# A change to a kernel

A Trainium2 kernel in raw Bass. Each change is traced through the code before it is run; then its result is given, and at the end why.

## The inputs

The reference program's inputs, by name, type and shape:

~~~text
L0_attn_hidden_states: float32 [2, 1024, 512]
L0_attn_qkv_w: float32 [12288, 512]
L0_attn_out_w: float32 [512, 4096]
L0_attn_gate_w: float32 [4096, 512]
L0_attn_norm_w: float32 [4096]
L0_ffn_gate_t: int32 [1792, 512]
L0_ffn_up_t: int32 [1792, 512]
L0_ffn_down_t: int32 [512, 1792]
L0_ffn_gate_s: float32 [1792]
L0_ffn_up_s: float32 [1792]
L0_ffn_down_s: float32 [512]
~~~

## The kernel

This version passes the check below. Parts that the changes do not touch are left out, as marked.

~~~python
from contextlib import ExitStack
import concourse.bass as bass
from concourse import mybir
from concourse.alu_op_type import AluOpType as ALU
P = 128
BATCH, SEQ, HID = 2, 1024, 512
TOK = BATCH * SEQ
HEADS, HD = 32, 128
FF = 1792
LN_EPS = 1e-5
RMS_EPS = 1e-5
SEG = 512
NSEG = TOK // SEG
SEGS_PER_BATCH = SEQ // SEG
CH = SEG // P
TILES = TOK // P
HT = HID // P
PAIRS = HEADS // 2
STEPS = PAIRS * NSEG
KK, QQ, VV, GG = range(4)
TAB_D, TAB_Q, TAB_K, TAB_B = 0, 2 * P, 4 * P, 4 * P + 2
TAB = 4 * P + 4
FG = FF // (2 * P)
FSTEPS = FG * NSEG
GU_INTS = 2 * FF * HID
# ... lines 26 to 34 left out
def wait(eng, sem, value):
    if isinstance(value, int) and value <= 0:
        return
    eng.wait_ge(sem, value)
def states_before(a, odd):
    return 7 * a + (1 if odd else 0)
def sandwich_kernel(nc, x, w_attn, w_out, norm_w, tables, w_ints, ffn_scales, down_s, out):
    ctx = ExitStack()
    with ctx:
        def sem(name):
            return ctx.enter_context(nc.semaphore(name))
        def sb(name, shape, dt=F32, scope=ctx):
            return scope.enter_context(nc.sbuf_tensor(name, shape, dt))
# ... lines 48 to 62 stand in the diff
        part_max = sb("part_max", [P, 1])
        all_max = sb("all_max", [P, 1])
        wide = sb("wide", [P, 1], I32)
        def bank(name):
            return ctx.enter_context(nc.psum_tensor(name, [P, SEG], F32))
        proj_ps = [bank("proj_ps0"), bank("proj_ps1")]
        kt_at = [bank("kt_at0"), bank("kt_at1")]
        sc_st = [bank("sc_st0"), bank("sc_st1")]
        yp = [bank("yp0"), bank("yp1")]
        ln1_ring = kt_at + sc_st + yp
        x_in = [sem(f"x_in{s}") for s in range(NSEG)]
        raw_in = [sem("raw_in0"), sem("raw_in1")]
        table_in, ow_in, norm_in = sem("table_in"), sem("ow_in"), sem("norm_in")
        const_done = sem("const_done")
# ... lines 77 to 82 stand in the diff
        xlo_done = sem("xlo_done")
        y_cleared = sem("y_cleared")
        ss_cleared = sem("ss_cleared")
        whi_done, wlo_done = sem("whi_done"), sem("wlo_done")
        ow_scaled, owhi_done, owlo_done = sem("ow_scaled"), sem("owhi_done"), sem("owlo_done")
        table_ready = sem("table_ready")
        proj_done = sem("proj_done")
# ... lines 90 to 100 left out
        state_done = sem("state_done")
        gated_done = sem("gated_done")
        yacc_done = sem("yacc_done")
        qd_done = sem("qd_done")
        ss_done = sem("ss_done")
        glo_done = sem("glo_done")
# ... lines 107 to 110 left out
        part_done = sem("part_done")
# ... lines 112 to 123 stand in the diff
        hid_done = sem("hid_done")
        hhi_done, hlo_done = sem("hhi_done"), sem("hlo_done")
        down_done = sem("down_done")
        y2_cleared = sem("y2_cleared")
        y2acc_done = sem("y2acc_done")
        final_done = sem("final_done")
        out_sent = sem("out_sent")
        two = ExitStack()
# ... lines 132 to 143 left out
        g = sb("g", [P, 2, SEG], scope=two)
        v = sb("v", [P, CH, 2, HD], scope=two)
        kd = sb("kd", [P, 2, CH, HD], scope=two)
        pd = sb("pd", [P, 2, CH, P], scope=two)
        state = sb("state", [P, 2, CH, HD], scope=two)
# ... lines 149 to 168 stand in the diff
        three.close()
        ffn_ps = [proj_ps[0], proj_ps[1], kt_at[0], kt_at[1]]
        w_ffn = w_ints[0:GU_INTS].rearrange("(g p t u r f) -> g p t u r f", p=P, t=2, u=2, r=HT, f=P)
        w_down = w_ints[GU_INTS:].rearrange("(g p f n) -> g p f n", p=P, f=2, n=HID)
        w_blocks = w_ints.rearrange("(c p n) -> c p n", p=P, n=HID)
        x_tiles = x.rearrange("(s t p) h -> s p t h", t=CH, p=P)
        out_tiles = out.rearrange("(s t p) h -> s p t h", t=CH, p=P)
        block = ctx.enter_context(nc.Block())
        def tokens(seg):
# ... lines 178 to 183 stand in the diff
                wait(sp, wlo_done, 4 * p + kind - 1)
                sp.dma_start(raw[:, kind % 2], w_attn[p, kind]).then_inc(raw_in[kind % 2], 16)
            def pair_tables(p):
                wait(sp, table_ready, p)
                sp.dma_start(table_stage[:, :], tables[p]).then_inc(table_in, 16)
            def pair_out_weights(p):
# ... lines 190 to 203 stand in the diff
                attn_weights(p, KK)
                attn_weights(p, QQ)
                pair_tables(p)
# ... lines 207 to 228 stand in the diff
                sp.wait_ge(final_done, CH * (s + 1))
                sp.dma_start(out_tiles[s], y[:, s * CH:(s + 1) * CH]).then_inc(out_sent, 16)
            sp.wait_ge(out_sent, 16 * NSEG)
        @block.gpsimd
        def _(pool):
# ... lines 234 to 241 left out
            def attention(a, seg):
                for h in range(2):
                    pool.wait_ge(silu_done, 6 * a + 3 + h)
                    wait(pool, attn_done, 2 * a + h - 1)
                    decay = table[:, TAB_Q + h * P:TAB_Q + (h + 1) * P]
                    pool.tensor_tensor(qd[:, h].rearrange("p (c n) -> p c n", c=CH),
                                       q[:, h].rearrange("p (c n) -> p c n", c=CH),
                                       decay.unsqueeze(1).to_broadcast([P, CH, P]),
                                       ALU.mult).then_inc(qd_done, 1)
                for h in range(2):
                    pool.wait_ge(sq_done, 2 * a + h + 1)
                    wait(pool, ss_done, 2 * a + h)
                    pool.tensor_tensor(sumsq[:, tokens(seg)], sumsq[:, tokens(seg)], sq[:, h],
                                       ALU.add).then_inc(ss_done, 1)
                for h in range(2):
                    pool.wait_ge(ghi_done, 2 * a + h + 1)
                    pool.tensor_tensor(g_lo[:, h], g[:, h], g_hi[:, h].bitcast(F32),
                                       ALU.subtract).then_inc(glo_done, 1)
# ... lines 260 to 263 left out
            pool.memset(ones[:, :], 1.0).then_inc(const_done, 1)
# ... lines 265 to 270 stand in the diff
            split_out_lo(0)
            with pool.Fori(0, PAIRS - 1) as i:
                for j in range(NSEG):
# ... lines 274 to 276 left out
                    attention(a, (1 + j) % NSEG)
                    if j == 1:
                        for kind in range(4):
# ... lines 280 to 316 stand in the diff
                               ACT.Copy).then_inc(xhi_done, 1)
            def split_hi(p, kind, n):
                act.wait_ge(raw_in[kind % 2], 32 * p + 16 * (kind // 2) + 16)
                if n is not None:
                    act.wait_ge(proj_done, 8 * n + (2, 4, 6, 8)[kind])
                act.activation(w_hi[:, kind], raw[:, kind % 2], ACT.Copy).then_inc(whi_done, 1)
# ... lines 323 to 350 left out
            def square(a, h):
                act.wait_ge(attn_done, 2 * a + h + 1)
                wait(act, ss_done, 2 * a + h - 1)
                act.activation(sq[:, h], kt_at[h][:, :], ACT.Square).then_inc(sq_done, 1)
            def gated_hi(a, h):
# ... lines 356 to 362 stand in the diff
                    k_decay(a, h)
                    if n is not None:
                        sigmoid(n, h)
# ... lines 366 to 401 stand in the diff
                for j in range(NSEG):
# ... lines 403 to 407 left out
                    step(a, a + 1, table_count=i + 2 if j == 3 else None,
                         split=i + 1 if j == 1 else None, out_split=i + 1 if j == 3 else None)
            step(0, 1, table_count=1, out_split=0)
            with act.Fori(0, CHECK_PAIRS) as i:
# ... lines 412 to 429 stand in the diff
                act.activation(hid[:, t], ffn_ps[2 * t][:, :], ACT.Sigmoid,
                               scale=fs[:, t:t + 1]).then_inc(fsig_done, 1)
            def hidden_hi(m, par, t):
                act.wait_ge(hid_done, 2 * m + t + 1)
                wait(act, down_done, 4 * (m - 1))
                act.activation(h_hi[:, par, t], hid[:, t], ACT.Copy).then_inc(hhi_done, 1)
            def ffn_step(m, par, scales=None, split=None, down=None):
                if scales is not None:
                    act.wait_ge(fs_ready, scales)
                if down is not None:
                    down_split_hi(down, m - 1)
                for t in range(2):
                    ffn_sigmoid(m, t)
# ... lines 443 to 502 stand in the diff
                                  x_hi[:, :, chunk(t)].bitcast(F32), ALU.subtract).then_inc(xlo_done, 1)
            def next_table(a, p):
                wait(dve, kd_done, 2 * a)
                wait(dve, qd_done, 2 * a)
# ... lines 507 to 539 left out
            def gate(a, h):
                dve.wait_ge(sq_done, 2 * a + h + 1)
                dve.wait_ge(sig_done, 8 * a + 7 + h)
                dve.tensor_tensor(g[:, h], kt_at[h][:, :], g[:, h], ALU.mult).then_inc(gated_done, 1)
            def add_out(a, seg, t):
# ... lines 545 to 551 stand in the diff
                for h in range(2):
                    decay_scores(a, h)
                    if n is not None:
# ... lines 555 to 586 stand in the diff
                dve.tensor_reduce(block_max[:, j:j + 1], check[:, :], AX.X, ALU.max,
# ... lines 588 to 591 left out
            def four_steps(i, checks):
                for j in range(NSEG):
                    a = 4 * i + 1 + j
                    step(a, (1 + j) % NSEG, a + 1, pair=i + 1 if j == 3 else None)
# ... lines 596 to 602 stand in the diff
            dve.wait_ge(max_done, WIDTH_CHECKS)
# ... lines 604 to 624 stand in the diff
                                         ALU.mult, ALU.mult).then_inc(fgate_done, 1)
                dve.wait_ge(fproj_done, 4 * m + 2 * t + 2)
# ... lines 627 to 714 stand in the diff
                terms = []
# ... lines 716 to 725 left out
            def transpose_x(t, src, psum, count):
                pe.wait_ge(normed, count)
                for h in range(HT):
                    last = pe.transpose(psum[:, chunk(h)], src[:, chunk(h)], ident[:, :])
                last.then_inc(xt_done, 1)
# ... lines 731 to 782 left out
            def project_out(a, t, new_pair=None):
                if t == 0:
                    pe.wait_ge(glo_done, 2 * a + 2)
                    if new_pair is not None:
                        pe.wait_ge(owlo_done, new_pair + 1)
                wait(pe, yacc_done, 4 * a + t - 1)
                split_product(yp[t % 2][:, :],
# ... lines 790 to 801 stand in the diff
                next_unit(1)
                contributions(a, odd, 0)
                contributions(a, odd, 1)
                next_unit(2)
# ... lines 806 to 813 stand in the diff
                next_unit(7)
                project_out(a, 2)
                project_out(a, 3)
# ... lines 817 to 825 left out
            pe.wait_ge(xlo_done, TILES)
            step(0, 0, 1, pair_a=0)
            with pe.Fori(0, PAIRS - 1) as i:
                for j in range(NSEG):
# ... lines 830 to 838 stand in the diff
                    pe.wait_ge(flo_done, 2 * new_group + t + 1)
                wait(pe, hid_done, 2 * (m - 1) + t + 1)
                split_product(ffn_ps[u][:, :],
                              [(f_hi[:, t, up, r], f_lo[:, t, up, r]) for r in range(HT)],
# ... lines 843 to 856 left out
            def ffn_step(narrow, m, seg, d, par, new_group=None, down_group=None):
                for t in range(2):
                    if m is not None:
                        ffn_unit(narrow, m, seg, 2 * t, new_group)
                        ffn_unit(narrow, m, seg, 2 * t + 1, new_group)
# ... lines 862 to 899 stand in the diff
                ffn_half(False)
# ... lines 901 to 929 left out
    w_ffn = gu.transpose(1, 5, 2, 0, 4, 3)
    w_down = np.asarray(L0_ffn_down_t).reshape(HID, FG, 2, P).transpose(1, 3, 2, 0)
    scales = np.stack([np.asarray(L0_ffn_gate_s), np.asarray(L0_ffn_up_s)]).reshape(2, FG, 2, P)
# ... lines 933 to 947 left out
~~~

## The check

Each version is built for the chip and then run in the instruction-level simulator with its race detector on. The run must end, and the outputs must be finite and agree with the reference within bounds. A version can fail by a data race, a semaphore race, a deadlock, NaN or inf, wrong values, a read of memory that it has not written, or a refusal by the build. The simulator fills memory that was never written with NaN and refuses most reads of bytes that still belong to an earlier tile.

## Change 1, to the kernel above

~~~diff
--- before.py
+++ after.py
@@ -48,15 +48,14 @@
         x_hi = sb("x_hi", [P, HT, TOK], F32R)
         x_lo = sb("x_lo", [P, HT, TOK], F32R)
         y = sb("y", [P, TILES, HID])
-        sumsq = sb("sumsq", [P, TOK])
-        sq = sb("sq", [P, 2, SEG])
         ident = sb("ident", [P, P])
         ones = sb("ones", [P, 1])
-        stats = sb("stats", [P, CH, 6])
-        meanvar = sb("meanvar", [P, CH, 2])
-        var_eps = sb("var_eps", [P, CH])
-        stdev = sb("stdev", [P, CH])
-        rstd = sb("rstd", [P, CH])
+        stats = sb("stats", [P, 4, CH, 6])
+        meanvar = sb("meanvar", [P, 4, CH, 2])
+        var_eps = sb("var_eps", [P, 4, CH])
+        stdev = sb("stdev", [P, 4, CH])
+        rstd = sb("rstd", [P, 4, CH])
+        shift = sb("shift", [P, 4, CH])
         rms_term = sb("rms_term", [P, TILES])
         block_max = sb("block_max", [P, CHECKS_PER_PAIR])
         ints_max = sb("ints_max", [P, CHECKS_PER_PAIR])
@@ -77,6 +76,7 @@
         ln_own = sem("ln_own")
         var_ready = sem("var_ready")
         sd_ready = sem("sd_ready")
+        scale_ready = sem("scale_ready")
         normed = sem("normed")
         xt_done = sem("xt_done")
         xhi_done = sem("xhi_done")
@@ -112,12 +112,14 @@
         all_max_done = sem("all_max_done")
         wide_ready = sem("wide_ready")
         ssum_done = sem("ssum_done")
-        xres_in = sem("xres_in")
+        rms_ready = sem("rms_ready")
+        xres_in = [sem("xres_in0"), sem("xres_in1")]
+        mid_added = sem("mid_added")
         ds_in = sem("ds_in")
         fraw_in, draw_in, fs_in = sem("fraw_in"), sem("draw_in"), sem("fs_in")
         fs_ready = sem("fs_ready")
-        fhi_done, flo_done = sem("fhi_done"), sem("flo_done")
-        dhi_done, dlo_done = sem("dhi_done"), sem("dlo_done")
+        fhi_done, fcv_done, flo_done = sem("fhi_done"), sem("fcv_done"), sem("flo_done")
+        dhi_done, dcv_done, dlo_done = sem("dhi_done"), sem("dcv_done"), sem("dlo_done")
         fproj_done = sem("fproj_done")
         fsig_done = sem("fsig_done")
         fgate_done = sem("fgate_done")
@@ -149,20 +151,22 @@
         g_hi = sb("g_hi", [P, 2, SEG], F32R, two)
         g_lo = sb("g_lo", [P, 2, SEG], F32R, two)
         check = sb("check", [P, HID], I32, two)
+        sq = sb("sq", [P, 2, SEG], scope=two)
+        sumsq = sb("sumsq", [P, TOK], scope=two)
         two.close()
         three = ExitStack()
-        xres = sb("xres", [P, CH, HID], scope=three)
+        xn = sb("xn", [P, CH, HID], scope=three)
         f_hi = sb("f_hi", [P, 2, 2, HT, P], F32R, three)
         f_lo = sb("f_lo", [P, 2, 2, HT, P], F32R, three)
         fraw = sb("fraw", [P, 2, 2, HT, P], I32, three)
         d_hi = sb("d_hi", [P, 2, HID], F32R, three)
         d_lo = sb("d_lo", [P, 2, HID], F32R, three)
+        xres = sb("xres", [P, 2, HID], scope=three)
         draw = sb("draw", [P, 2, HID], I32, three)
         fs_stage = sb("fs_stage", [P, 4], scope=three)
         fs = sb("fs", [P, 4], scope=three)
         ds = sb("ds", [P, HID], scope=three)
         y2 = sb("y2", [P, TILES, HID], scope=three)
-        xn = y2[:, TILES - CH:TILES]
         hid = sb("hid", [P, 2, SEG], scope=three)
         h_hi = sb("h_hi", [P, 2, 2, SEG], F32R, three)
         h_lo = sb("h_lo", [P, 2, 2, SEG], F32R, three)
@@ -178,6 +182,10 @@
             return slice(seg * SEG, (seg + 1) * SEG)
         def chunk(c):
             return slice(c * P, (c + 1) * P)
+        norm_a, norm_b = (4, 6, 8, 9), (5, 7, 10, 11)
+        norm_c = (12, 13, 14, 15)
+        def normed_count(number, t):
+            return CH * number + t + 1
         @block.sync
         def _(sp):
             def attn_weights(p, kind):
@@ -190,14 +198,14 @@
                 wait(sp, owlo_done, p)
                 sp.dma_start(ow[:, :, :], w_out[p]).then_inc(ow_in, 16)
                 sp.dma_start(nw[:, :], norm_w[p]).then_inc(norm_in, 16)
-            sp.dma_start(y[:, 0:CH], x_tiles[0]).then_inc(x_in[0], 16)
-            attn_weights(0, KK)
-            attn_weights(0, QQ)
-            sp.dma_start(y[:, CH:2 * CH], x_tiles[1]).then_inc(x_in[1], 16)
+            for s in range(NSEG):
+                sp.dma_start(y[:, s * CH:(s + 1) * CH], x_tiles[s]).then_inc(x_in[s], 16)
+                if s == 0:
+                    attn_weights(0, KK)
+                if s == 1:
+                    attn_weights(0, QQ)
             attn_weights(0, VV)
             attn_weights(0, GG)
-            sp.dma_start(y[:, 2 * CH:3 * CH], x_tiles[2]).then_inc(x_in[2], 16)
-            sp.dma_start(y[:, 3 * CH:4 * CH], x_tiles[3]).then_inc(x_in[3], 16)
             pair_tables(0)
             pair_out_weights(0)
             with sp.Fori(1, PAIRS) as p:
@@ -207,22 +215,31 @@
                 pair_out_weights(p)
                 attn_weights(p, VV)
                 attn_weights(p, GG)
-            sp.wait_ge(wlo_done, 4 * PAIRS)
-            sp.dma_start(xres[:, :, :], x_tiles[0]).then_inc(xres_in, 16)
+            def residual(tile):
+                wait(sp, mid_added, tile - 1)
+                sp.dma_start(xres[:, tile % 2], x_tiles[tile // CH, :, tile % CH])\
+                  .then_inc(xres_in[tile % 2], 16)
             def ffn_weights(n):
                 wait(sp, flo_done, 2 * n)
                 sp.dma_start(fraw[:, :, :, :, :], w_ffn[n]).then_inc(fraw_in, 16)
+                wait(sp, fs_ready, n)
+                sp.dma_start(fs_stage[:, :], ffn_scales[n]).then_inc(fs_in, 16)
                 wait(sp, dlo_done, n)
                 sp.dma_start(draw[:, :, :], w_down[n]).then_inc(draw_in, 16)
-                wait(sp, fs_ready, n)
-                sp.dma_start(fs_stage[:, :], ffn_scales[n]).then_inc(fs_in, 16)
+            sp.wait_ge(owlo_done, PAIRS)
+            for tile in range(CH):
+                residual(tile)
+            sp.wait_ge(proj_done, 8 * STEPS)
+            sp.dma_start(fraw[:, :, :, :, :], w_ffn[0]).then_inc(fraw_in, 16)
+            for tile in range(CH, 3 * CH):
+                residual(tile)
             sp.wait_ge(yacc_done, 4 * STEPS)
-            sp.wait_ge(ss_done, 2 * STEPS)
-            ffn_weights(0)
+            sp.wait_ge(ssum_done, NSEG)
+            sp.dma_start(fs_stage[:, :], ffn_scales[0]).then_inc(fs_in, 16)
+            sp.dma_start(draw[:, :, :], w_down[0]).then_inc(draw_in, 16)
             sp.dma_start(ds[:, :], down_s.partition_broadcast(P)).then_inc(ds_in, 16)
-            for s in range(1, NSEG):
-                sp.wait_ge(normed, TILES + 2 * CH * s - CH + 1)
-                sp.dma_start(xres[:, :, :], x_tiles[s]).then_inc(xres_in, 16)
+            for tile in range(3 * CH, TILES):
+                residual(tile)
             with sp.Fori(1, FG) as n:
                 ffn_weights(n)
             for s in range(NSEG):
@@ -265,6 +282,10 @@
             pool.memset(sumsq[:, :], 0.0).then_inc(ss_cleared, 1)
             for kind in range(4):
                 split_lo(0, kind)
+            for s in range(NSEG):
+                pool.wait_ge(xt_done, CH * (s + 1))
+                pool.memset(y[:, s * CH:(s + 1) * CH].rearrange("p t h -> p (t h)"), 0.0)\
+                    .then_inc(y_cleared, 1)
             pool.wait_ge(ss_cleared, 1)
             pool.wait_ge(table_ready, 1)
             attention(0, 0)
@@ -280,37 +301,72 @@
                             split_lo(i + 1, kind)
                     if j == 3:
                         split_out_lo(i + 1)
-            for j in range(NSEG - 1):
-                attention(STEPS - 3 + j, 1 + j)
+            def add_residual(s):
+                for t in range(CH):
+                    tile = s * CH + t
+                    pool.wait_ge(normed, normed_count(norm_a[s], t))
+                    pool.wait_ge(xres_in[tile % 2], 16 * (tile // 2 + 1))
+                    pool.tensor_tensor(y[:, tile], y[:, tile], xres[:, tile % 2],
+                                       ALU.add).then_inc(mid_added, 1)
             pool.wait_ge(part_done, 1)
             pool.partition_all_reduce(all_max[:, :], part_max[:, :], P,
                                       bass.bass_isa.ReduceOp.max).then_inc(all_max_done, 1)
+            for j in range(NSEG - 2):
+                attention(STEPS - 3 + j, 1 + j)
+                add_residual(j)
+            attention(STEPS - 1, NSEG - 1)
+            def ffn_split_lo(n, t):
+                pool.wait_ge(fcv_done, 2 * n + t + 1)
+                pool.tensor_tensor(f_lo[:, t], fraw[:, t].bitcast(F32), f_hi[:, t].bitcast(F32),
+                                   ALU.subtract).then_inc(flo_done, 1)
+            def down_split_lo(n):
+                pool.wait_ge(dcv_done, n + 1)
+                pool.tensor_tensor(d_lo[:, :, :], draw[:, :, :].bitcast(F32),
+                                   d_hi[:, :, :].bitcast(F32), ALU.subtract).then_inc(dlo_done, 1)
             def hidden(n, par):
                 for t in range(2):
                     pool.wait_ge(hhi_done, 2 * n + t + 1)
                     pool.tensor_tensor(h_lo[:, par, t], hid[:, t], h_hi[:, par, t].bitcast(F32),
                                        ALU.subtract).then_inc(hlo_done, 1)
+            for t in range(2):
+                ffn_split_lo(0, t)
+            add_residual(2)
+            down_split_lo(0)
             hidden(0, 0)
+            add_residual(3)
             hidden(1, 1)
+            pool.memset(y2[:, 2 * CH:].rearrange("p t h -> p (t h)"), 0.0).then_inc(y2_cleared, 1)
+            hidden(2, 0)
             with pool.Fori(0, FG - 1) as i:
                 for j in range(NSEG):
-                    hidden(4 * i + 2 + j, j % 2)
+                    hidden(4 * i + 3 + j, (1 + j) % 2)
+                    if j == 0:
+                        for t in range(2):
+                            ffn_split_lo(i + 1, t)
+                    if j == 2:
+                        down_split_lo(i + 1)
             def last_residual(s):
                 for t in range(CH):
                     tile = s * CH + t
-                    pool.wait_ge(normed, 3 * TILES + tile + 1)
+                    pool.wait_ge(normed, normed_count(norm_c[s], t))
                     pool.tensor_tensor(y[:, tile], y[:, tile], y2[:, tile],
                                        ALU.add).then_inc(final_done, 1)
-            hidden(FSTEPS - 2, 0)
             last_residual(0)
             hidden(FSTEPS - 1, 1)
             for s in range(1, NSEG):
                 last_residual(s)
         @block.scalar
         def _(act):
-            def square_root(count):
-                act.wait_ge(var_ready, count + 1)
-                act.activation(stdev[:, :], var_eps[:, :], ACT.Sqrt).then_inc(sd_ready, 1)
+            def square_root(number):
+                act.wait_ge(var_ready, number + 1)
+                act.activation(stdev[:, number % 4], var_eps[:, number % 4],
+                               ACT.Sqrt).then_inc(sd_ready, 1)
+            def normalise(src, dst, number):
+                act.wait_ge(scale_ready, number + 1)
+                for t in range(CH):
+                    act.activation(dst(t), src(t), ACT.Identity,
+                                   bias=shift[:, number % 4, t:t + 1],
+                                   scale=rstd[:, number % 4, t:t + 1]).then_inc(normed, 1)
             def x_hi_part(t, psum, count):
                 act.wait_ge(xt_done, count + 1)
                 act.activation(x_hi[:, :, chunk(t)], psum[:, :].rearrange("p (h n) -> p h n", h=HT),
@@ -356,7 +412,10 @@
                 act.wait_ge(gated_done, 2 * a + h + 1)
                 wait(act, yproj_done, 4 * a)
                 act.activation(g_hi[:, h], g[:, h], ACT.Copy).then_inc(ghi_done, 1)
-            def step(a, n, table_count=None, split=None, out_split=None):
+            def nothing():
+                pass
+            def step(a, n, table_count=None, split=None, out_split=None, after_q=nothing,
+                     after_gate=(nothing, nothing), after_v=nothing):
                 if table_count is not None:
                     act.wait_ge(table_ready, table_count)
                 for h in range(2):
@@ -366,36 +425,47 @@
                 if n is not None:
                     sigmoid(n, 2)
                     sigmoid(n, 3)
+                after_q()
                 square(a, 0)
                 square(a, 1)
                 if out_split is not None:
                     split_out_hi(out_split, a)
                 gated_hi(a, 0)
                 gated_hi(a, 1)
+                after_gate[0]()
                 if n is not None:
                     sigmoid(n, 4)
                     if split is not None:
                         split_hi(split, KK, n)
+                after_gate[1]()
+                if n is not None:
                     sigmoid(n, 5)
                     if split is not None:
                         split_hi(split, QQ, n)
+                after_v()
+                if n is not None:
                     sigmoid(n, 6)
                     if split is not None:
                         split_hi(split, VV, n)
                     sigmoid(n, 7)
                     if split is not None:
                         split_hi(split, GG, n)
+            def y_tile(s):
+                return lambda t: y[:, s * CH + t]
+            square_root(0)
+            normalise(y_tile(0), y_tile(0), 0)
             split_hi(0, KK, None)
-            split_hi(0, QQ, None)
-            square_root(0)
             for t in range(CH):
                 x_hi_part(t, ln1_ring[t % 6], t)
+            split_hi(0, QQ, None)
+            for s in range(1, NSEG):
+                square_root(s)
             split_hi(0, VV, None)
             split_hi(0, GG, None)
-            for s in range(1, NSEG):
-                square_root(s)
             for u in range(8):
                 sigmoid(0, u)
+                if u in (0, 2, 4):
+                    normalise(y_tile(1 + u // 2), y_tile(1 + u // 2), 1 + u // 2)
                 for t in range(CH + 2 * u, min(CH + 2 * u + 2, TILES)):
                     x_hi_part(t, ln1_ring[t % 6], t)
             def four_steps(i, checks):
@@ -412,18 +482,41 @@
                 four_steps(i, True)
             with act.Fori(CHECK_PAIRS, PAIRS - 1) as i:
                 four_steps(i, False)
-            step(STEPS - 3, STEPS - 2)
-            step(STEPS - 2, STEPS - 1)
-            step(STEPS - 1, None)
+            def mid_hi(s, tiles):
+                for t in tiles:
+                    x_hi_part(s * CH + t, sc_st[(t + 1) % 2], TILES + s * CH + t)
+            def root_b_and_xn(s):
+                square_root(norm_b[s])
+                normalise_b(s)
+            def normalise_a(s):
+                normalise(y_tile(s), y_tile(s), norm_a[s])
+            def normalise_b(s):
+                if s > 0:
+                    act.wait_ge(xt_done, TILES + CH * s)
+                normalise(y_tile(s), lambda t: xn[:, t], norm_b[s])
+            step(STEPS - 3, STEPS - 2, after_v=lambda: square_root(norm_a[0]))
+            normalise_a(0)
+            act.wait_ge(wlo_done, 4 * PAIRS)
+            step(STEPS - 2, STEPS - 1, after_q=lambda: root_b_and_xn(0),
+                 after_gate=(lambda: mid_hi(0, (0, 1)), lambda: mid_hi(0, (2, 3))),
+                 after_v=lambda: square_root(norm_a[1]))
+            normalise_a(1)
+            step(STEPS - 1, None, after_q=lambda: root_b_and_xn(1),
+                 after_gate=(lambda: mid_hi(1, range(CH)), nothing))
             def ffn_split_hi(n, t, m):
                 act.wait_ge(fraw_in, 16 * (n + 1))
                 if m is not None:
                     act.wait_ge(fproj_done, 4 * m + 2 * t + 2)
                 act.activation(f_hi[:, t], fraw[:, t], ACT.Copy).then_inc(fhi_done, 1)
+                act.wait_ge(fhi_done, 2 * n + t + 1)
+                act.activation(fraw[:, t].bitcast(F32), fraw[:, t], ACT.Copy).then_inc(fcv_done, 1)
             def down_split_hi(n, d):
                 act.wait_ge(draw_in, 16 * (n + 1))
                 wait(act, down_done, 4 * d)
                 act.activation(d_hi[:, :, :], draw[:, :, :], ACT.Copy).then_inc(dhi_done, 1)
+                act.wait_ge(dhi_done, n + 1)
+                act.activation(draw[:, :, :].bitcast(F32), draw[:, :, :], ACT.Copy)\
+                    .then_inc(dcv_done, 1)
             def ffn_sigmoid(m, t):
                 act.wait_ge(fproj_done, 4 * m + 2 * t + 1)
                 wait(act, hlo_done, 2 * m + t - 1)
@@ -443,60 +536,60 @@
                     hidden_hi(m, par, t)
                     if split is not None:
                         ffn_split_hi(split, t, m)
-            def mid_norm(s):
-                square_root(NSEG + 2 * s)
-                square_root(NSEG + 2 * s + 1)
-                for t in range(CH):
-                    x_hi_part(s * CH + t, sc_st[t % 2], TILES + s * CH + t)
+            ffn_split_hi(0, 0, None)
+            square_root(norm_a[2])
+            normalise_a(2)
+            ffn_split_hi(0, 1, None)
+            square_root(norm_a[3])
+            normalise_a(3)
             act.wait_ge(yacc_done, 4 * STEPS)
-            act.wait_ge(ss_done, 2 * STEPS)
-            ffn_split_hi(0, 0, None)
-            ffn_split_hi(0, 1, None)
-            mid_norm(0)
+            act.wait_ge(ssum_done, NSEG)
+            down_split_hi(0, 0)
             ffn_step(0, 0, scales=1)
-            mid_norm(1)
-            ffn_step(1, 1, down=0)
-            mid_norm(2)
-            mid_norm(3)
+            root_b_and_xn(2)
+            ffn_step(1, 1)
+            mid_hi(2, range(CH))
+            root_b_and_xn(3)
+            ffn_step(2, 0)
+            mid_hi(3, range(CH))
             with act.Fori(0, FG - 1) as i:
                 for j in range(NSEG):
-                    ffn_step(4 * i + 2 + j, j % 2, scales=i + 2 if j == 2 else None,
-                             split=i + 1 if j == 1 else None, down=i + 1 if j == 3 else None)
-            square_root(3 * NSEG)
-            ffn_step(FSTEPS - 2, 0)
-            square_root(3 * NSEG + 1)
+                    ffn_step(4 * i + 3 + j, (1 + j) % 2, scales=i + 2 if j == 1 else None,
+                             split=i + 1 if j == 0 else None, down=i + 1 if j == 2 else None)
+            def final_norm(s):
+                square_root(norm_c[s])
+                normalise(lambda t: y2[:, s * CH + t], lambda t: y2[:, s * CH + t], norm_c[s])
+            final_norm(0)
             ffn_step(FSTEPS - 1, 1)
-            square_root(3 * NSEG + 2)
-            square_root(3 * NSEG + 3)
+            for s in range(1, NSEG):
+                final_norm(s)
         @block.vector
         def _(dve):
             own = [0]
-            def norm_statistics(src, extra=None):
+            def norm_statistics(src, number, extra=None):
+                z = number % 4
                 for t in range(CH):
-                    dve.bn_stats(stats[:, t], src(t)).then_inc(ln_own, 1)
+                    dve.bn_stats(stats[:, z, t], src(t)).then_inc(ln_own, 1)
                 own[0] += CH
                 dve.wait_ge(ln_own, own[0])
                 for t in range(CH):
-                    dve.bn_aggr(meanvar[:, t], stats[:, t]).then_inc(ln_own, 1)
+                    dve.bn_aggr(meanvar[:, z, t], stats[:, z, t]).then_inc(ln_own, 1)
                 own[0] += CH
                 dve.wait_ge(ln_own, own[0])
                 if extra is None:
-                    dve.tensor_scalar(var_eps[:, :], meanvar[:, :, 1], LN_EPS, None,
+                    dve.tensor_scalar(var_eps[:, z], meanvar[:, z, :, 1], LN_EPS, None,
                                       ALU.add).then_inc(var_ready, 1)
                 else:
-                    dve.tensor_tensor(var_eps[:, :], meanvar[:, :, 1], extra,
+                    dve.tensor_tensor(var_eps[:, z], meanvar[:, z, :, 1], extra,
                                       ALU.add).then_inc(var_ready, 1)
-            def normalise(src, dst, number):
+            def norm_scales(number):
+                z = number % 4
                 dve.wait_ge(sd_ready, number + 1)
-                dve.reciprocal(rstd[:, :], stdev[:, :]).then_inc(ln_own, 1)
+                dve.reciprocal(rstd[:, z], stdev[:, z]).then_inc(ln_own, 1)
                 own[0] += 1
                 dve.wait_ge(ln_own, own[0])
-                for t in range(CH):
-                    dve.tensor_scalar(dst(t), src(t), meanvar[:, t, 0:1], rstd[:, t:t + 1],
-                                      ALU.subtract, ALU.mult).then_inc(normed, 1)
-            def layer_norm(src, dst, number, extra=None):
-                norm_statistics(src, extra)
-                normalise(src, dst, number)
+                dve.scalar_tensor_tensor(shift[:, z], meanvar[:, z, :, 0], -1.0, rstd[:, z],
+                                         ALU.mult, ALU.mult).then_inc(scale_ready, 1)
             def x_lo_part(t, psum, count):
                 dve.wait_ge(xhi_done, count + 1)
                 dve.tensor_tensor(x_lo[:, :, chunk(t)], psum[:, :].rearrange("p (h n) -> p h n", h=HT),
@@ -545,7 +638,10 @@
                 dve.wait_ge(yproj_done, 4 * a + t + 1)
                 tile = y[:, seg * CH + t]
                 dve.tensor_tensor(tile, yp[t % 2][:, :], tile, ALU.add).then_inc(yacc_done, 1)
-            def step(a, seg, n, pair=None):
+            def nothing():
+                pass
+            def step(a, seg, n, pair=None, after_state=nothing, after_q=nothing,
+                     after_gate=(nothing, nothing), after_v=nothing):
                 odd = seg % 2
                 if pair is not None:
                     next_table(a, pair)
@@ -555,32 +651,41 @@
                         silu(n, h)
                 update_state(a, odd, 0)
                 update_state(a, odd, 1)
+                after_state()
                 if n is not None:
                     silu(n, 2)
                     silu(n, 3)
+                after_q()
                 if pair is not None:
                     scale_out_weights(pair)
                 gate(a, 0)
                 gate(a, 1)
+                after_gate[0]()
                 if n is not None:
                     silu(n, 4)
+                after_gate[1]()
+                if n is not None:
                     silu(n, 5)
+                after_v()
                 for t in range(CH):
                     add_out(a, seg, t)
-            for s in range(NSEG):
+            def y_tile(s):
+                return lambda t: y[:, s * CH + t]
+            dve.wait_ge(x_in[0], 16)
+            norm_statistics(y_tile(0), 0)
+            norm_scales(0)
+            for t in range(CH):
+                x_lo_part(t, ln1_ring[t % 6], t)
+            for s in range(1, NSEG):
                 dve.wait_ge(x_in[s], 16)
-                layer_norm(lambda t: y[:, s * CH + t], lambda t: y[:, s * CH + t], s)
-                if s == 0:
-                    for t in range(CH):
-                        x_lo_part(t, ln1_ring[t % 6], t)
+                norm_statistics(y_tile(s), s)
             for u in range(8):
                 if u < 6:
                     silu(0, u)
+                if u in (0, 2, 4):
+                    norm_scales(1 + u // 2)
                 for t in range(CH + 2 * u, min(CH + 2 * u + 2, TILES)):
                     x_lo_part(t, ln1_ring[t % 6], t)
-            dve.wait_ge(xt_done, TILES)
-            dve.memset(y[:, :, :].rearrange("p t h -> p (t h)"), 0.0).then_inc(y_cleared, 1)
-            dve.wait_ge(y_cleared, 1)
             def look_at_block(c, j):
                 dve.wait_ge(check_in, 16 * (c + 1))
                 dve.wait_ge(max_done, c)
@@ -596,7 +701,9 @@
                     if checks and j < CHECKS_PER_PAIR:
                         look_at_block(CHECKS_PER_PAIR * i + j, j)
             dve.memset(ints_max[:, :], 0.0).then_inc(max_cleared, 1)
+            dve.wait_ge(y_cleared, 1)
             step(0, 0, 1, pair=0)
+            dve.wait_ge(y_cleared, NSEG)
             dve.wait_ge(max_cleared, 1)
             with dve.Fori(0, CHECK_PAIRS) as i:
                 four_steps(i, True)
@@ -604,21 +711,47 @@
             dve.tensor_reduce(part_max[:, :], ints_max[:, :], AX.X, ALU.max).then_inc(part_done, 1)
             with dve.Fori(CHECK_PAIRS, PAIRS - 1) as i:
                 four_steps(i, False)
-            step(STEPS - 3, 1, STEPS - 2)
-            step(STEPS - 2, 2, STEPS - 1)
-            step(STEPS - 1, 3, None)
+            def rms(segments):
+                dve.wait_ge(ssum_done, segments[-1] + 1)
+                count = CH * len(segments)
+                dve.tensor_scalar(rms_term[:, CH * segments[0]:CH * segments[0] + count],
+                                  sc_st[0][:, 0:count], LN_EPS / (HEADS * HD), LN_EPS * RMS_EPS,
+                                  ALU.mult, ALU.add).then_inc(rms_ready, len(segments))
+            def statistics_a(s):
+                dve.wait_ge(rms_ready, s + 1)
+                dve.wait_ge(yacc_done, 4 * (STEPS - NSEG + s + 1))
+                norm_statistics(y_tile(s), norm_a[s], extra=rms_term[:, s * CH:(s + 1) * CH])
+            def statistics_b(s):
+                dve.wait_ge(mid_added, CH * (s + 1))
+                norm_statistics(y_tile(s), norm_b[s])
+            def mid_lo(s, tiles):
+                for t in tiles:
+                    x_lo_part(s * CH + t, sc_st[(t + 1) % 2], TILES + s * CH + t)
+            def rms_and_statistics_a(segments):
+                rms(segments)
+                statistics_a(segments[0])
+            dve.wait_ge(all_max_done, 1)
+            dve.tensor_scalar(wide[:, :], all_max[:, :], F32R_EXACT, None,
+                              ALU.is_gt).then_inc(wide_ready, 1)
+            step(STEPS - 3, 1, STEPS - 2, after_v=lambda: rms_and_statistics_a((0,)))
+            norm_scales(norm_a[0])
+            step(STEPS - 2, 2, STEPS - 1, after_state=lambda: statistics_b(0),
+                 after_q=lambda: norm_scales(norm_b[0]),
+                 after_gate=(lambda: mid_lo(0, (0, 1)), lambda: mid_lo(0, (2, 3))),
+                 after_v=lambda: rms_and_statistics_a((1,)))
+            norm_scales(norm_a[1])
+            step(STEPS - 1, 3, None, after_state=lambda: statistics_b(1),
+                 after_q=lambda: norm_scales(norm_b[1]),
+                 after_gate=(lambda: mid_lo(1, range(CH)), nothing),
+                 after_v=lambda: rms_and_statistics_a((2, 3)))
+            norm_scales(norm_a[2])
+            statistics_a(3)
+            norm_scales(norm_a[3])
             def new_scales(n):
+                wait(dve, hid_done, 2 * NSEG * n)
                 dve.wait_ge(fs_in, 16 * (n + 1))
                 dve.tensor_copy(fs[:, :], fs_stage[:, :]).then_inc(fs_ready, 1)
                 dve.wait_ge(fs_ready, n + 1)
-            def ffn_split_lo(n, t):
-                dve.wait_ge(fhi_done, 2 * n + t + 1)
-                dve.tensor_tensor(f_lo[:, t], fraw[:, t], f_hi[:, t].bitcast(F32),
-                                  ALU.subtract).then_inc(flo_done, 1)
-            def down_split_lo(n):
-                dve.wait_ge(dhi_done, n + 1)
-                dve.tensor_tensor(d_lo[:, :, :], draw[:, :, :], d_hi[:, :, :].bitcast(F32),
-                                  ALU.subtract).then_inc(dlo_done, 1)
             def hidden(m, t):
                 dve.wait_ge(fsig_done, 2 * m + t + 1)
                 dve.scalar_tensor_tensor(hid[:, t], ffn_ps[2 * t][:, :], fs[:, t:t + 1], hid[:, t],
@@ -627,88 +760,62 @@
                 dve.wait_ge(fgate_done, 2 * m + t + 1)
                 dve.scalar_tensor_tensor(hid[:, t], ffn_ps[2 * t + 1][:, :], fs[:, 2 + t:3 + t],
                                          hid[:, t], ALU.mult, ALU.mult).then_inc(hid_done, 1)
-            def add_down(d, seg, t):
+            def add_down(d, seg, t, first=False):
                 dve.wait_ge(down_done, 4 * d + t + 1)
                 tile = y2[:, seg * CH + t]
-                dve.tensor_tensor(tile, yp[t % 2][:, :], tile, ALU.add).then_inc(y2acc_done, 1)
-            def ffn_step(m, d, seg, scales=None, split=None, down=None):
+                if first:
+                    dve.tensor_copy(tile, yp[t % 2][:, :]).then_inc(y2acc_done, 1)
+                else:
+                    dve.tensor_tensor(tile, yp[t % 2][:, :], tile, ALU.add).then_inc(y2acc_done, 1)
+            def ffn_step(m, d, seg, scales=None):
                 if scales is not None:
                     new_scales(scales)
-                if down is not None:
-                    down_split_lo(down)
                 for t in range(2):
-                    if m is not None:
-                        hidden(m, t)
-                        if split is not None:
-                            ffn_split_lo(split, t)
-                    if d is not None:
-                        add_down(d, seg, 2 * t)
-                        add_down(d, seg, 2 * t + 1)
-            def mid_norm(s):
-                def tile(t):
-                    return y[:, s * CH + t]
-                layer_norm(tile, tile, NSEG + 2 * s, extra=rms_term[:, s * CH:(s + 1) * CH])
-                dve.wait_ge(normed, TILES + 2 * CH * s + CH)
-                dve.wait_ge(xres_in, 16 * (s + 1))
-                seg = y[:, s * CH:(s + 1) * CH].rearrange("p t h -> p (t h)")
-                dve.tensor_tensor(seg, seg, xres[:, :, :].rearrange("p t h -> p (t h)"),
-                                  ALU.add).then_inc(ln_own, 1)
-                own[0] += 1
-                dve.wait_ge(ln_own, own[0])
-                wait(dve, xt_done, TILES + CH * s)
-                layer_norm(tile, lambda t: xn[:, t], NSEG + 2 * s + 1)
-                for t in range(CH):
-                    x_lo_part(s * CH + t, sc_st[t % 2], TILES + s * CH + t)
-            def final_norm_a(s):
+                    hidden(m, t)
+                    add_down(d, seg, 2 * t)
+                    add_down(d, seg, 2 * t + 1)
+            def statistics_c(s):
                 dve.wait_ge(y2acc_done, NSEG * CH * (FG - 1) + CH * (s + 1))
                 for t in range(CH):
                     dve.tensor_tensor(y2[:, s * CH + t], y2[:, s * CH + t], ds[:, :],
                                       ALU.mult).then_inc(ln_own, 1)
                 own[0] += CH
                 dve.wait_ge(ln_own, own[0])
-                norm_statistics(lambda t: y2[:, s * CH + t])
-            def final_norm_b(s):
-                normalise(lambda t: y2[:, s * CH + t], lambda t: y2[:, s * CH + t], 3 * NSEG + s)
-            dve.wait_ge(all_max_done, 1)
-            dve.tensor_scalar(wide[:, :], all_max[:, :], F32R_EXACT, None,
-                              ALU.is_gt).then_inc(wide_ready, 1)
-            dve.wait_ge(glo_done, 2 * STEPS)
-            dve.memset(y2[:, 0:TILES - CH].rearrange("p t h -> p (t h)"), 0.0).then_inc(y2_cleared, 1)
-            dve.wait_ge(ssum_done, 1)
-            dve.tensor_scalar(rms_term[:, :], sc_st[0][:, 0:TILES], LN_EPS / (HEADS * HD),
-                              LN_EPS * RMS_EPS, ALU.mult, ALU.add).then_inc(ln_own, 1)
-            own[0] += 1
-            dve.wait_ge(ln_own, own[0])
-            ffn_split_lo(0, 0)
-            ffn_split_lo(0, 1)
-            mid_norm(0)
+                norm_statistics(lambda t: y2[:, s * CH + t], norm_c[s])
             new_scales(0)
-            ffn_step(0, None, None)
+            for t in range(2):
+                hidden(0, t)
+            statistics_b(2)
+            norm_scales(norm_b[2])
+            for t in range(2):
+                hidden(1, t)
+            mid_lo(2, range(CH))
+            for t in range(CH):
+                add_down(0, 0, t, first=True)
+            statistics_b(3)
+            norm_scales(norm_b[3])
+            for t in range(2):
+                hidden(2, t)
+            for t in range(CH):
+                add_down(1, 1, t, first=True)
+            mid_lo(3, range(CH))
             dve.wait_ge(y2_cleared, 1)
-            mid_norm(1)
-            ffn_step(1, 0, 0, down=0)
-            mid_norm(2)
-            mid_norm(3)
-            dve.wait_ge(xt_done, 2 * TILES)
-            dve.memset(xn.rearrange("p t h -> p (t h)"), 0.0).then_inc(y2_cleared, 1)
-            dve.wait_ge(y2_cleared, 2)
             with dve.Fori(0, FG - 1) as i:
                 for j in range(NSEG):
-                    m = 4 * i + 2 + j
-                    ffn_step(m, m - 1, (1 + j) % NSEG, scales=i + 1 if j == 2 else None,
-                             split=i + 1 if j == 1 else None, down=i + 1 if j == 3 else None)
+                    m = 4 * i + 3 + j
+                    ffn_step(m, m - 1, (2 + j) % NSEG, scales=i + 1 if j == 1 else None)
             dve.wait_ge(ds_in, 16)
-            final_norm_a(0)
-            ffn_step(FSTEPS - 2, FSTEPS - 3, 1)
-            final_norm_b(0)
-            final_norm_a(1)
+            statistics_c(0)
+            norm_scales(norm_c[0])
             ffn_step(FSTEPS - 1, FSTEPS - 2, 2)
-            final_norm_b(1)
-            final_norm_a(2)
-            final_norm_b(2)
-            ffn_step(None, FSTEPS - 1, 3)
-            final_norm_a(3)
-            final_norm_b(3)
+            statistics_c(1)
+            norm_scales(norm_c[1])
+            statistics_c(2)
+            norm_scales(norm_c[2])
+            for t in range(CH):
+                add_down(FSTEPS - 1, 3, t)
+            statistics_c(3)
+            norm_scales(norm_c[3])
         @block.tensor
         def _(pe):
             def split_product(psum, stationary, moving, done=None, drop=None):
@@ -790,12 +897,33 @@
                               [(g_hi[:, h, chunk(t)], g_lo[:, h, chunk(t)]) for h in range(2)],
                               [(ow_hi[:, h], ow_lo[:, h]) for h in range(2)],
                               yproj_done)
-            def step(a, seg, n, pair_n=None, pair_a=None):
+            def sums_of_squares(segments):
+                pe.wait_ge(ss_done, 2 * (STEPS - NSEG + segments[-1] + 1))
+                wait(pe, xlo_done, TILES + CH * segments[0])
+                for s in segments:
+                    for t in range(CH):
+                        col = CH * (s - segments[0]) + t
+                        last = pe.matmul(sc_st[0][:, col:col + 1], sumsq[:, chunk(s * CH + t)],
+                                         ones[:, :], start=True, stop=True)
+                last.then_inc(ssum_done, len(segments))
+            def mid_transposes(s, tiles):
+                for t in tiles:
+                    tile = s * CH + t
+                    wait(pe, xlo_done, TILES + tile - 1)
+                    if t == 1:
+                        pe.wait_ge(rms_ready, (1, 2, 4, 4)[s])
+                    transpose_x(tile, xn[:, t], sc_st[(t + 1) % 2], normed_count(norm_b[s], t))
+            def nothing():
+                pass
+            def step(a, seg, n, pair_n=None, pair_a=None, rms=None, after_attend=nothing,
+                     after_v=(nothing, nothing)):
                 odd = seg % 2
                 seg_n = (seg + 1) % NSEG
                 def next_unit(u):
                     if n is not None:
                         unit(n, seg_n, u, pair_n)
+                if rms is not None:
+                    pe.wait_ge(rms_ready, rms)
                 transposes_and_scores(a, 0)
                 next_unit(0)
                 transposes_and_scores(a, 1)
@@ -806,8 +934,11 @@
                 next_unit(3)
                 attend(a, odd, 0)
                 attend(a, odd, 1)
+                after_attend()
                 next_unit(4)
+                after_v[0]()
                 next_unit(5)
+                after_v[1]()
                 next_unit(6)
                 project_out(a, 0, pair_a)
                 project_out(a, 1)
@@ -830,9 +961,11 @@
                     a = 4 * i + 1 + j
                     step(a, (1 + j) % NSEG, a + 1, pair_n=i + 1 if j == 2 else None,
                          pair_a=i + 1 if j == 3 else None)
-            step(STEPS - 3, 1, STEPS - 2)
-            step(STEPS - 2, 2, STEPS - 1)
-            step(STEPS - 1, 3, None)
+            step(STEPS - 3, 1, STEPS - 2, after_v=(nothing, lambda: sums_of_squares((0,))))
+            step(STEPS - 2, 2, STEPS - 1, rms=1, after_attend=lambda: mid_transposes(0, (0, 1)),
+                 after_v=(lambda: mid_transposes(0, (2, 3)), lambda: sums_of_squares((1,))))
+            step(STEPS - 1, 3, None, rms=2, after_attend=lambda: mid_transposes(1, range(CH)),
+                 after_v=(nothing, lambda: sums_of_squares((2, 3))))
             def ffn_unit(narrow, m, seg, u, new_group=None):
                 t, up = u // 2, u % 2
                 if new_group is not None and up == 0:
@@ -862,38 +995,29 @@
                     if d is not None:
                         project_down(narrow, d, par, 2 * t, down_group)
                         project_down(narrow, d, par, 2 * t + 1)
-            def mid_transposes(s):
-                for t in range(CH):
-                    count = TILES + s * CH + t
-                    wait(pe, xlo_done, count - 1)
-                    transpose_x(s * CH + t, xn[:, t], sc_st[t % 2],
-                                TILES + 2 * CH * s + CH + t + 1)
-            pe.wait_ge(ss_done, 2 * STEPS)
-            pe.wait_ge(state_done, states_before(STEPS, False))
-            for t in range(TILES):
-                last = pe.matmul(sc_st[0][:, t:t + 1], sumsq[:, chunk(t)], ones[:, :],
-                                 start=True, stop=True)
-            last.then_inc(ssum_done, 1)
-            pe.wait_ge(gated_done, 2 * STEPS)
-            mid_transposes(0)
-            pe.wait_ge(xlo_done, TILES + CH)
             def ffn_half(narrow):
-                ffn_step(narrow, 0, 0, None, None, new_group=0)
-                mid_transposes(1)
-                pe.wait_ge(xlo_done, TILES + 2 * CH)
-                ffn_step(narrow, 1, 1, 0, 0, down_group=0)
-                mid_transposes(2)
-                mid_transposes(3)
+                def project(m):
+                    pe.wait_ge(xlo_done, TILES + CH * (m + 1))
+                    ffn_step(narrow, m, m, None, None, new_group=0 if m == 0 else None)
+                def down(d):
+                    ffn_step(narrow, None, None, d, d % 2, down_group=0 if d == 0 else None)
+                pe.wait_ge(gated_done, 2 * STEPS)
+                project(0)
+                project(1)
+                mid_transposes(2, range(CH))
+                down(0)
+                project(2)
+                down(1)
+                mid_transposes(3, range(CH))
                 pe.wait_ge(xlo_done, 2 * TILES)
                 with pe.Fori(0, FG - 1) as i:
                     for j in range(NSEG):
-                        m = 4 * i + 2 + j
-                        ffn_step(narrow, m, (2 + j) % NSEG, m - 1, (1 + j) % 2,
-                                 new_group=i + 1 if j == 2 else None,
-                                 down_group=i + 1 if j == 3 else None)
-                ffn_step(narrow, FSTEPS - 2, 2, FSTEPS - 3, 1)
-                ffn_step(narrow, FSTEPS - 1, 3, FSTEPS - 2, 0)
-                ffn_step(narrow, None, None, FSTEPS - 1, 1)
+                        m = 4 * i + 3 + j
+                        ffn_step(narrow, m, (3 + j) % NSEG, m - 1, j % 2,
+                                 new_group=i + 1 if j == 1 else None,
+                                 down_group=i + 1 if j == 2 else None)
+                ffn_step(narrow, FSTEPS - 1, NSEG - 1, FSTEPS - 2, 0)
+                down(FSTEPS - 1)
             pe.wait_ge(wide_ready, 1)
             needs_lo = pe.value_load(wide[0:1, 0:1], min_val=0, max_val=1)
             with pe.If(needs_lo == 1):
~~~

### Trace

1. Hunks in order.
 - Buffers: sumsq and sq move into scope `two`. stats, meanvar, var_eps, stdev and rstd gain four slots, and shift is new. xn becomes a tile of its own and xres becomes two tiles.
 - Semaphores: scale_ready, rms_ready, xres_in[2], mid_added, fcv_done and dcv_done are new.
 - Sync: x loads are reordered; `residual(tile)` is new; first FFN loads are issued one by one.
 - GpSimd: clears y, adds residuals, and takes over ffn_split_lo, down_split_lo and half of the y2 clear. Its FFN loop now starts at m = 3.
 - Scalar: takes over normalise, plus the in-place casts of fraw and draw. Its FFN loop starts at m = 3.
 - Vector: statistics and scales only; rms by segment; `add_down(..., first=True)`; loop from m = 3.
 - Tensor: sums_of_squares and mid_transposes go inside the last attention steps; `ffn_half` is reordered, loop from m = 3.

2. Space. sq and sumsq (4096 + 8192 bytes) move from the outer scope to `two`, so the total through `two` grows only by the small slots: 288 + 96 + 48 + 48 + 48 + 64 = 592 bytes. `three` gains an 8192-byte xn, and xres goes from 8192 to 4096, while the outer scope loses 12288. Most of `two` is left out, so the total cannot be formed.

3. Norm slots. Vector runs statistics as numbers 4, 5, 6, 7, 8, 9, 10, 11 (a0, b0, a1, b1, a2, a3, b2, b3). Scalar normalises in the same order, so `normed_count(number, t) = 4*number + t + 1` matches the single incrementing engine. Slots `number % 4` are reused after four norms. For number 8, `statistics_a(2)` follows `statistics_b(1)`, which waited for mid_added 8. That means normed reached norm 6, so norm 4's reads ended earlier.

4. Residual ring. `residual(2)` waits mid_added 1, so tile 0 has been added before xres[0] is refilled. xres_in[0] then rises to 32, and the add of tile 2 waits for 16*(2//2+1) = 32. For tile 15: SP waits mid_added 14, so tile 13 is added, and the consumer waits 128 on xres_in[1]. Each parity has at most one transfer in flight, so partial counts cannot mix, which the Trainium skill's DMA page warns of.

5. Does the prologue stall? SP sends fraw before residual(4), so Scalar's `ffn_split_hi(0, 0)` can run, and GpSimd's two ffn_split_lo calls precede add_residual(2). draw is sent after residual(11), which waits mid_added 10. Those adds need only norm_a[2], which Scalar does before `down_split_hi(0, 0)`. GpSimd then does down_split_lo(0) before hidden(0, 0), so dlo_done is 1 before down(0). Next, add_residual(3) needs tiles 12 to 15, and SP reaches them after ds. statistics_b(3) waits mid_added 16, which does not depend on hidden(1, 1). The prologue drains.

6. y2. Segments 0 and 1 are written by `first=True` copies with d = 0 and 1. Tiles 8 to 15 are cleared by GpSimd, and Vector waits `y2_cleared` 1 before the loop's first add at d = 2. Every tile has a value before the first addition.

7. FFN loop, weights f. At i = 0, j = 0, m = 3: Scalar recasts f for group 1 per t after fproj_done 4*3+2t+2, the last use in group 0. GpSimd finishes hidden(3) and then does ffn_split_lo(1, t). Tensor needs flo_done at m = 4 (j = 1), after all of m = 3 is projected. No loop of waits arises here. Scales: fs is rewritten after hid_done 8 at m = 4, in agreement with group 1.

8. FFN loop, weights d. Could the same placement for `down_split_lo` stall? At i = 0, j = 2: m = 5, d = 4, the first use of group 1's down weights, and `down_group=i + 1 if j == 2` is 1. Scalar issues down_split_hi(1, 4) at the start of m = 5; it waits down_done 16 (d = 0..3), which Tensor completes at m = 4, so dcv_done reaches 2.
 GpSimd at j = 2 runs `hidden(4 * i + 3 + j, ...)`, that is hidden(5), and only afterwards `if j == 2: down_split_lo(i + 1)`. hidden(5) covers both t and waits hhi_done 11 and then 12.

9. Tensor in ffn_step(m = 5, d = 4) runs, for t = 0: units 0 and 1 of m = 5, then `project_down(narrow, d, par, 2 * t, down_group)`; only for t = 1 do units 2 and 3 follow. project_down's body is left out. Its only argument that announces the new group is down_group, as new_group in ffn_unit leads to `pe.wait_ge(flo_done, 2 * new_group + t + 1)`. Its first call multiplies by group 1's down weights, and d_lo's sole producer signal is dlo_done, here 2.
 - dlo_done 2 comes from GpSimd's down_split_lo(1), behind hidden(5).
 - hidden(5) at t = 1 needs hhi_done 12, from Scalar's hidden_hi(5, t = 1), which waits hid_done 12.
 - hid_done 12 needs Vector's hidden(5, 1), hence fproj for units 2 and 3 of m = 5.
 - Tensor issues those units behind project_down t = 0, and each engine's stream is in order.
 The cycle is closed on every schedule: Tensor, GpSimd, Scalar, Vector, Tensor.

10. Does a branch escape? Both `ffn_half` versions take the same step order, and the printed flo wait sits directly under `if new_group is not None and up == 0`, independent of narrow. If the unseen down wait were absent, a Tensor read of d_lo would be unordered with GpSimd's write; the printed signals point to the wait. The prologue differs because down_split_lo(0) precedes hidden(0, 0) there.

11. Other places. `then_inc(ssum_done, 2)` and `then_inc(rms_ready, 2)` increment by two on compute instructions, where the Trainium skill's overview says compute semaphores go by 1; the builder's reaction is not shown. GpSimd operands are all in SBUF. The in-place casts wait for fhi_done and dhi_done first.

12. Weighing. The stall at m = 5 of the first loop trip is certain given a wait on dlo_done in project_down; increments by two and the 592 bytes are only possibilities. The forecast is that the run stops with Tensor waiting for dlo_done and GpSimd for hhi_done 12.

Verdict before the run: it deadlocks (chance of passing: 7 in 100).

### Result

The version deadlocked.

~~~text
DeadlockException: Deadlock detected!
simulate(): machine quiescent with 8 timeline(s) still parked — deadlock:
  Core 0: ACT waits for PE, PE waits for PL, PL waits for ACT.
  The program has branches, so an instruction said to be still to come may never run.
  Core 0: ACT is stuck at I-1677 (EventSemaphore, just before kernel.py:523): fproj_done (Sem167) is 22 and must be >= 23. PE I-6288 (Matmult, kernel.py:830) adds 1 on each pass of its loop, and PE is stuck in that loop at I-6796; 19 more instructions would add to it.
  Core 0: PE is stuck at I-6796 (FusedRegOps, just before kernel.py:830): dlo_done (Sem166) is 1 and must be >= 2. PL I-576 (TensorTensor, kernel.py:324) would add 1, but comes 2 instructions after I-572, where PL is stuck.
  Core 0: PL is stuck at I-572 (TensorTensor, kernel.py:329): hhi_done (Sem171) is 11 and must be >= 12. ACT I-1585 (Activation, kernel.py:528) adds 1 on each pass of its loop, and ACT is stuck in that loop at I-1677; 9 more instructions would add to it.
  Core 0: SP is stuck at I-6687 (FusedRegOps, just before kernel.py:228): dlo_done (Sem166) is 1 and must be >= 2. PL I-576 (TensorTensor, kernel.py:324) would add 1, but comes 2 instructions after I-572, where PL is stuck.
  Core 0: DVE is stuck at I-3045 (TensorTensor, kernel.py:769): down_done (Sem173) is 16 and must be >= 17. PE I-6309 (Matmult, kernel.py:830) adds 1 on each pass of its loop, and PE is stuck in that loop a
~~~

## Trying a fix

Trace steps 8 and 9 found this cycle: PE needs `dlo_done` 2, PL's I-572 needs `hhi_done` 12, ACT needs `fproj_done` 23. `down_split_lo(i + 1)` must precede `hidden(5)`; its inputs, `dcv_done` 2 and `down_done` 16, need nothing from step 5's projections.

~~~diff
--- before.py
+++ after.py
@@ -340,10 +340,10 @@
             with pool.Fori(0, FG - 1) as i:
                 for j in range(NSEG):
+                    if j == 2:
+                        down_split_lo(i + 1)
                     hidden(4 * i + 3 + j, (1 + j) % 2)
                     if j == 0:
                         for t in range(2):
                             ffn_split_lo(i + 1, t)
-                    if j == 2:
-                        down_split_lo(i + 1)
             def last_residual(s):
                 for t in range(CH):
~~~

Scalar issues `down_split_hi` before step 5's sigmoids, so `dcv_done` 2 depends on `down_done` 16 and the loaded `draw`, and on nothing from step 5's projections. GpSimd then raises `dlo_done` to 2, and Tensor can project units 2 and 3. The write of `d_lo` still follows the last read of group 0. No count or space changes. `ffn_split_lo` is needed only one step later, so it may stay. The unvisited tail could still hide a fault, but its printed waits agree. Chance of passing: 86 in 100.

The patched version passed the check.

The run confirms that the reordered GpSimd loop ends with accepted values; the patched version was not run on a chip. It cures the cycle.

"must precede `hidden(5)`" is too strong: only the t = 1 half must follow the split. That the write of `d_lo` follows the last read of group 0 rests on where project_down's left-out body raises `down_done`; the message names a PE Matmult as what raises it, and the patched run reported no race.

## Why change 1 failed

The rule: a split that releases Tensor's down projection may not stand, on its in-order engine, behind a wait that needs work Tensor issues later. Before the change, Vector ran `down_split_lo(down)` at the head of its `ffn_step`, before `hidden`.

The rule comes from the code's waits and the message. On a chip (not run) the same waits would hang: the Trainium skill's hang page lists unsatisfiable semaphore waits as a cause.

The trace in hindsight. The forecast was right, and by the real cause; steps 8 and 9 decided it.

Step 1 is too broad for Tensor: only segments 0 and 1 of mid_transposes go inside the attention steps, while `mid_transposes(2, range(CH))` and `mid_transposes(3, range(CH))` stand in `ffn_half`.

Step 5 is false in "Those adds need only norm_a[2]": mid_added 10 counts tiles 0 to 9, so norm_a[0] and norm_a[1] are needed too, and every add also waits for xres_in.

Step 9 rested on project_down's left-out body; the message confirms its wait for dlo_done. The reported cycle omits Vector, because Scalar stops earlier, in `ffn_sigmoid`, than the hid_done wait that step 9 names.

Step 11's doubt about increments by two is settled for the checker: the patched version keeps them and passes. A chip is not settled by that. The run also ends step 2's doubt about space, since the patched version was built with the same buffers.

To carry over. When a weight-split is moved to another engine's loop, check that it precedes any wait on that engine that depends on work the consumer issues after its wait for the split; trace the first trip that switches weight groups, at half-step granularity.
